# A change to a kernel

A Trainium2 kernel in raw Bass for eight cores. Each change is traced through the code before it is run; then its result is given, and at the end why.

## The inputs

From the reference program:

~~~python
kernel_name = 'mk_prb_d1_jaxref_1024_ab427d'
def setup_inputs(seed: int = 0):
    np.random.seed(seed)
    _w = jnp.asarray
    def _L0_attn_setup():
        import jax, jax.numpy as jnp
        import numpy as np
        import math
        D_MODEL = 1024
        EMB = 1024
        key = jax.random.key(seed)
        ks = jax.random.split(key, 9)
        s = 1.0 / math.sqrt(EMB)
        x = jax.random.normal(ks[0], (4, 2048, EMB), dtype=jnp.float32)
        W1 = jax.random.uniform(ks[1], (EMB, EMB), minval=-s, maxval=s)
        b1 = jax.random.uniform(ks[2], (EMB,), minval=-s, maxval=s)
        W2 = jax.random.uniform(ks[3], (EMB, EMB), minval=-s, maxval=s)
        b2 = jax.random.uniform(ks[4], (EMB,), minval=-s, maxval=s)
        W3 = jax.random.uniform(ks[5], (EMB, EMB), minval=-s, maxval=s)
        b3 = jax.random.uniform(ks[6], (EMB,), minval=-s, maxval=s)
        W4 = jax.random.uniform(ks[7], (EMB, EMB), minval=-s, maxval=s)
        b4 = jax.random.uniform(ks[8], (EMB,), minval=-s, maxval=s)
        return {'x': x, 'W1': W1, 'b1': b1, 'W2': W2, 'b2': b2, 'W3': W3, 'b3': b3, 'W4': W4, 'b4': b4}
    _L0_attn_in = _L0_attn_setup()
    def _L0_ffn_setup():
        import jax, jax.numpy as jnp
        import numpy as np
        OUT_FEATURES = 512
        IN_FEATURES = 512
        def _unfold_tt(G1, G2):
            W = jnp.einsum('abcd,cefg->abefdg', G1, G2)
            return W.reshape(OUT_FEATURES, IN_FEATURES)
        key = jax.random.key(seed)
        ks = jax.random.split(key, 5)
        std = np.sqrt(2.0 / IN_FEATURES).astype(np.float32)
        x = jax.random.normal(ks[0], (8, 4096, 2 * IN_FEATURES), dtype=jnp.float32)
        G1_R = jax.random.uniform(ks[1], (1, 32, 4, 32), jnp.float32, -std, std)
        G2_R = jax.random.uniform(ks[2], (4, 16, 1, 16), jnp.float32, -std, std)
        G1_I = jax.random.uniform(ks[3], (1, 32, 4, 32), jnp.float32, -std, std)
        G2_I = jax.random.uniform(ks[4], (4, 16, 1, 16), jnp.float32, -std, std)
        bias_real = jnp.zeros((OUT_FEATURES,), jnp.float32)
        bias_imag = jnp.zeros((OUT_FEATURES,), jnp.float32)
        return {'x': x, 'G1_R': G1_R, 'G2_R': G2_R, 'G1_I': G1_I, 'G2_I': G2_I, 'bias_real': bias_real, 'bias_imag': bias_imag}
    _L0_ffn_in = _L0_ffn_setup()
    _d = {
        "L0_attn_x": _L0_attn_in["x"],
        "L0_attn_W1": _L0_attn_in["W1"],
        "L0_attn_b1": _L0_attn_in["b1"],
        "L0_attn_W2": _L0_attn_in["W2"],
        "L0_attn_b2": _L0_attn_in["b2"],
        "L0_attn_W3": _L0_attn_in["W3"],
        "L0_attn_b3": _L0_attn_in["b3"],
        "L0_attn_W4": _L0_attn_in["W4"],
        "L0_attn_b4": _L0_attn_in["b4"],
        "L0_ffn_G1_R": _L0_ffn_in["G1_R"],
        "L0_ffn_G2_R": _L0_ffn_in["G2_R"],
        "L0_ffn_G1_I": _L0_ffn_in["G1_I"],
        "L0_ffn_G2_I": _L0_ffn_in["G2_I"],
        "L0_ffn_bias_real": _L0_ffn_in["bias_real"],
        "L0_ffn_bias_imag": _L0_ffn_in["bias_imag"],
    }
    _x0 = _d["L0_attn_x"]
    _d["L0_attn_x"] = jax.random.normal(jax.random.fold_in(jax.random.key(seed), 1), (8, 4096, 1024), dtype=_x0.dtype)
    del _x0
    return _d
~~~

## The kernel

This version passes the check below.

~~~python
import numpy as np
import concourse.bass as bass
import concourse.mybir as mybir
from concourse.bass_utils import run_bass_kernel_spmd
from contextlib import ExitStack
F32 = mybir.dt.float32
BF16 = mybir.dt.bfloat16
AF = mybir.ActivationFunctionType
ALU = mybir.AluOpType
AX = mybir.AxisListType
D = 1024
NCORES = 8
SCALE = 0.03125
T = 4096
NT = T // 128
NTB = T // 512
NGRP = NT // 4
AFOLD = 13
NPE = 8
def build_nc():
    nc = bass.Bass("TRN2", target_bir_lowering=False,
                   dynamic_dma_scratch_size=8192)
    x_d = nc.dram_tensor("x", [T, D], F32, kind="ExternalInput").ap()
    w1_d = nc.dram_tensor("W1", [D, D], F32, kind="ExternalInput").ap()
    b1_d = nc.dram_tensor("b1", [D], F32, kind="ExternalInput").ap()
    w2_d = nc.dram_tensor("W2", [D, D], F32, kind="ExternalInput").ap()
    b2_d = nc.dram_tensor("b2", [D], F32, kind="ExternalInput").ap()
    w3_d = nc.dram_tensor("W3", [D, D], F32, kind="ExternalInput").ap()
    b3_d = nc.dram_tensor("b3", [D], F32, kind="ExternalInput").ap()
    w4_d = nc.dram_tensor("W4", [D, D], F32, kind="ExternalInput").ap()
    b4_d = nc.dram_tensor("b4", [D], F32, kind="ExternalInput").ap()
    g1r_d = nc.dram_tensor("G1R", [1, 32, 4, 32], F32, kind="ExternalInput").ap()
    g2r_d = nc.dram_tensor("G2R", [4, 16, 1, 16], F32, kind="ExternalInput").ap()
    g1i_d = nc.dram_tensor("G1I", [1, 32, 4, 32], F32, kind="ExternalInput").ap()
    g2i_d = nc.dram_tensor("G2I", [4, 16, 1, 16], F32, kind="ExternalInput").ap()
    br_d = nc.dram_tensor("brl", [512], F32, kind="ExternalInput").ap()
    bi_d = nc.dram_tensor("bim", [512], F32, kind="ExternalInput").ap()
    out_d = nc.dram_tensor("out", [T, D], F32, kind="ExternalOutput").ap()
    es = ExitStack()
    E = es.enter_context
    XT = E(nc.sbuf_tensor("XT", [128, 8, T], BF16))
    V = E(nc.sbuf_tensor("V", [128, NT, D], BF16))
    A = E(nc.sbuf_tensor("A", [128, 8, D], BF16))
    Wf = E(nc.sbuf_tensor("Wf", [128, 4, 1536], BF16))
    S = E(nc.sbuf_tensor("S", [128, 2048], F32))
    Et = E(nc.sbuf_tensor("Et", [128, 4096], BF16))
    ET = E(nc.sbuf_tensor("ET", [128, 2, 32, 128], BF16))
    GT = E(nc.sbuf_tensor("GT", [128, 8, 512], BF16))
    xr = E(nc.sbuf_tensor("xr", [128, 2, D], F32))
    cb = E(nc.sbuf_tensor("cb", [128, D], F32))
    ub = E(nc.sbuf_tensor("ub", [128, D], F32))
    XS = E(nc.sbuf_tensor("XS", [128, 4, 128], BF16))
    junk = E(nc.sbuf_tensor("junk", [128, D], BF16))
    b1c = E(nc.sbuf_tensor("b1c", [128, 8], BF16))
    cc = E(nc.sbuf_tensor("cc", [128, 9], F32))
    su = E(nc.sbuf_tensor("su", [128, 1], F32))
    nsc = E(nc.sbuf_tensor("nsc", [128, 1], F32))
    rstd = E(nc.sbuf_tensor("rstd", [128, NT], F32))
    nmr = E(nc.sbuf_tensor("nmr", [128, NT], F32))
    c2 = E(nc.sbuf_tensor("c2", [128, NT], F32))
    mx8 = E(nc.sbuf_tensor("mx8", [128, 8], F32))
    mxv = E(nc.sbuf_tensor("mxv", [128, 1], F32))
    mxr = E(nc.sbuf_tensor("mxr", [128, 1], F32))
    rraw = E(nc.sbuf_tensor("rraw", [128, 1], F32))
    rrow = E(nc.sbuf_tensor("rrow", [128, 1], F32))
    ngm = E(nc.sbuf_tensor("ngm", [128, 1], F32))
    r8 = E(nc.sbuf_tensor("r8", [128, 2, 2], F32))
    rsm = E(nc.sbuf_tensor("rsm", [128, 1], F32))
    rrv = E(nc.sbuf_tensor("rrv", [128, 1], F32))
    xg = [S[:, 0:1024], S[:, 1024:2048], xr[:, 0, :], Et[:, 2048:4096].bitcast(F32)]
    b4_in = xr[:, 1, :]
    bias_in = xr[:, 1, :]
    W3raw = V[:, 8:16, :]
    W4raw = V[:, 16:24, :]
    W2raw = V[:, 24:32, :]
    W2T = XT[:, :, 3072:4096]
    W1raw = A
    W1T = V[:, 24:32, :]
    W3T = XT[:, :, 3072:4096]
    W4half = [W4raw[:, :, 0:512], W4raw[:, :, 512:1024]]
    W34 = ET[:, :, :, :].rearrange("p a b c -> p (a b c)").rearrange("p (k n) -> p k n", k=8)
    ident = XS[:, 0, :]
    bn6 = XS[:, 1, 0:96].bitcast(F32).rearrange("p (s n) -> p s n", s=4)
    bn2 = XS[:, 1, 96:112].bitcast(F32).rearrange("p (s n) -> p s n", s=4)
    vep = XS[:, 1, 112:120].bitcast(F32).unsqueeze(2)
    sd1 = XS[:, 1, 120:128].bitcast(F32).unsqueeze(2)
    xnn = [Et[:, 0:1024], Et[:, 1024:2048]]
    aflat = A[:, :, :].rearrange("p a n -> p (a n)").bitcast(F32)
    g1e = [aflat[:, 512 * ri:512 * (ri + 1)].rearrange("p (q d g) -> p q d g", q=4, d=8)
           for ri in range(2)]
    g2e = [aflat[0:64, 1024 + 128 * ri:1152 + 128 * ri].rearrange("p (d g) -> p d g", d=8)
           for ri in range(2)]
    g1x = [Wf[:, :, 1024 + 256 * ri:1280 + 256 * ri].bitcast(F32)
           .rearrange("p q (b c) -> p q b c", b=32) for ri in range(2)]
    g2x = [junk[:, 128 * ri:128 * (ri + 1)].bitcast(F32).rearrange("p (c e) -> p c e", c=4)
           for ri in range(2)]
    identF = aflat[:, 2432:2560]
    g1n = [aflat[:, 2560 + 32 * ri:2592 + 32 * ri] for ri in range(2)]
    g2n = [aflat[0:64, 2624 + 16 * ri:2640 + 16 * ri] for ri in range(2)]
    bn8 = aflat[0:24, 2656:2784]
    gtf = GT[:, :, :].rearrange("p a n -> p (a n)").bitcast(F32)
    wacc, wtmp = [gtf[:, 1024 * v:1024 * (v + 1)]
                  .rearrange("p (q b e) -> p q b e", q=2, b=32) for v in range(2)]
    rep = ub[:, :].bitcast(BF16).rearrange("p (s j n) -> p s j n", s=2, j=8)
    b2rep = rep[:, 0]
    b3rep = rep[:, 1]
    ring = E(nc.psum_tensor("ring", [128, 2048], F32))
    po = E(nc.psum_tensor("po", [128, 1024], F32))
    pf = E(nc.psum_tensor("pf", [128, 1024], F32))
    bank = [ring[:, 512 * b:512 * (b + 1)] for b in range(4)]
    pt = [bank[b].bitcast(BF16).rearrange("p (j n) -> p j n", j=8) for b in range(2)]
    big = [po, pf]
    obank = [po[:, 0:512], po[:, 512:1024], pf[:, 0:512], pf[:, 512:1024]]
    fold = ([(m, 0) for m in range(4)] + [(8, 0)] + [(m, 0) for m in range(4, 8)]
            + [(8, 1)] + [(m, 1) for m in range(8)])
    last = [pf[:, 0:512], po[:, 512:1024]]
    gps = [bank[2], bank[3]]
    g2ps = [bank[2][:, 0:64], bank[2][:, 64:128]]
    bps = bank[2][:, 128:152]
    def sem(name):
        return E(nc.semaphore(name))
    s_gtp, s_w3tp, s_w34m = sem("gtp"), sem("w3tp"), sem("w34m")
    s_xtp, s_vmm, s_w2tp = sem("xtp"), sem("vmm"), sem("w2tp")
    s_cm, s_am, s_ubm = sem("cm"), sem("am"), sem("ubm")
    s_gmm, s_smm, s_pv, s_pvl = sem("gmm"), sem("smm"), sem("pv"), sem("pvl")
    s_k1, s_k2, s_k3 = sem("k1"), sem("k2"), sem("k3")
    s_pt = [sem("pt0"), sem("pt1")]
    s_idf, s_g1e, s_rep, s_cbe = sem("idf"), sem("g1e"), sem("rep"), sem("cbe")
    s_wdv = sem("wdv")
    s_bns, s_bna, s_vep, s_nmr = sem("bns"), sem("bna"), sem("vep"), sem("nmr")
    s_c, s_ub, s_su, s_c2 = sem("c"), sem("ub"), sem("su"), sem("c2")
    s_smx, s_mxc, s_rraw, s_rrow = sem("smx"), sem("mxc"), sem("rraw"), sem("rrow")
    s_mxr, s_ngm, s_rs = sem("mxr"), sem("ngm"), sem("rs")
    s_add1, s_add2, s_add3 = sem("add1"), sem("add2"), sem("add3")
    s_rr, s_cmb = sem("rr"), sem("cmb")
    s_g2e, s_g1x, s_g2x = sem("g2e"), sem("g1x"), sem("g2x")
    s_ln, s_rstd, s_w34e = sem("ln"), sem("rstd"), sem("w34e")
    s_vev, s_ae, s_gev, s_scp, s_exp = sem("vev"), sem("ae"), sem("gev"), sem("scp"), sem("exp")
    s_id, s_nsc, s_lnap, s_wsum, s_cba = sem("id"), sem("nsc"), sem("lnap"), sem("wsum"), sem("cba")
    s_xs = sem("xs")
    d_g1 = [sem("d_g1r"), sem("d_g1i")]
    d_g2, d_bb, d_bc = sem("d_g2"), sem("d_bb"), sem("d_bc")
    d_w1t = [sem(f"d_w1t{k}") for k in range(4)]
    d_w2 = [sem(f"d_w2{k}") for k in range(4)]
    d_w1 = [sem(f"d_w1{k}") for k in range(4)]
    d_w4a = [sem(f"d_w4a{k}") for k in range(4)]
    d_w4b = sem("d_w4b")
    d_w3 = [sem(f"d_w3{k}") for k in range(8)]
    d_xg = [sem(f"d_xg{k}") for k in range(4)]
    d_xt = [sem("d_xt0"), sem("d_xt1")]
    d_xr = [sem("d_xr0"), sem("d_xr1")]
    d_t = [sem("d_t0"), sem("d_t1")]
    d_out = [sem("d_out0"), sem("d_out1")]
    def step_groups(k):
        w2 = [("w2", k - 1)] if 1 <= k < 9 else []
        return ([("xn", k + 2)] if k + 2 < NPE else []) + w2
    groups = ([("w3", m) for m in range(8)] + [("xn", 0), ("xn", 1)]
              + [g for k in range(NT) for g in step_groups(k)])
    seq = {g: q for q, g in enumerate(groups)}
    def turned(k):
        if k < NPE:
            q = seq["xn", k]
            return s_pt[q % 2], q // 2 + 1
        return d_xt[k % 2], 16 * ((k - NPE) // 2 + 1)
    def rows(k):
        return slice(k * 128, (k + 1) * 128)
    def sync_program(e):
        for ri, g1 in enumerate((g1r_d, g1i_d)):
            e.dma_start(g1n[ri], bass.AP(g1.tensor, 0, [[32, 128], [1, 32]])
                        ).then_inc(d_g1[ri], 16)
        e.wait_ge(d_w4b, 16)
        for k in range(4):
            e.dma_start(xg[k], x_d[rows(k), :]).then_inc(d_xg[k], 16)
        for k in range(NT):
            e.wait_ge(s_lnap, k + 1)
            if k >= NPE:
                if k == 24:
                    e.wait_ge(s_am, 16)
                e.dma_start_transpose(XT[:, :, rows(k)], xnn[k % 2]).then_inc(d_xt[k % 2], 16)
            if k + 4 < NT:
                e.dma_start(xg[k % 4], x_d[rows(k + 4), :]).then_inc(d_xg[k % 4], 16)
            if k in (11, 13, 15, 17):
                p = (k - 11) // 2
                if p == 0:
                    e.wait_ge(s_w2tp, 8)
                e.wait_ge(d_w1[p], 16)
                for m in (2 * p, 2 * p + 1):
                    e.dma_start_transpose(W1T[:, :, rows(m)], W1raw[:, m, :]
                                          ).then_inc(d_w1t[p], 16)
            if k == 22:
                e.dma_start(b4_in, bass.AP(b4_d.tensor, 0, [[0, 128], [1, 1024]])
                            ).then_inc(d_bb, 16)
            elif k == 27:
                e.wait_ge(s_cbe, 1)
                e.dma_start(bias_in[:, 0:512], bass.AP(br_d.tensor, 0, [[0, 128], [1, 512]])
                            ).then_inc(d_bb, 16)
                e.dma_start(bias_in[:, 512:1024], bass.AP(bi_d.tensor, 0, [[0, 128], [1, 512]])
                            ).then_inc(d_bb, 16)
        e.wait_ge(s_lnap, NT)
        e.dma_start(xr[:, 0, :], x_d[rows(0), :]).then_inc(d_xr[0], 16)
        e.wait_ge(s_cbe, 2)
        e.dma_start(xr[:, 1, :], x_d[rows(1), :]).then_inc(d_xr[1], 16)
        for i in range(NT):
            if i == 0:
                e.wait_ge(s_vmm, NT)
            elif i >= 2:
                e.wait_ge(s_pv, i - 1)
            for h in (1, 0):
                e.wait_ge(s_exp, 2 * i + 2 - h)
                e.dma_start_transpose(
                    ET[:, i % 2, 16 * h:16 * h + 16, :],
                    Et[:, 2048 * h:2048 * (h + 1)]).then_inc(d_t[h], 16)
            if i >= 1:
                o = i - 1
                e.wait_ge(s_cmb, o + 1)
                e.dma_start(out_d[rows(o), :], xr[:, o % 2, :]).then_inc(d_out[o % 2], 16)
                if i + 1 < NT:
                    e.wait_ge(d_out[o % 2], 16 * (o // 2 + 1))
                    e.dma_start(xr[:, o % 2, :], x_d[rows(i + 1), :]
                                ).then_inc(d_xr[o % 2], 16)
        o = NT - 1
        for h in range(2):
            e.wait_ge(s_cmb, NT + h)
            e.dma_start(out_d[rows(o), h * 512:(h + 1) * 512],
                        xr[:, o % 2, h * 512:(h + 1) * 512]).then_inc(d_out[o % 2], 16)
        e.wait_ge(d_out[0], 16 * (NT // 2))
        e.wait_ge(d_out[1], 16 * (NT // 2 + 1))
    def gpsimd_program(e):
        def load_pair(dst, src, k, done):
            e.dma_start(dst[:, 2 * k:2 * k + 2, :],
                        src[256 * k:256 * (k + 1), :]
                        .rearrange("(c p) n -> p c n", p=128)).then_inc(done, 16)
        def load_row(m):
            e.dma_start(W3raw[:, m, :], w3_d[rows(m), :]).then_inc(d_w3[m], 16)
        load_row(0)
        e.memset(ident[:, :], 0.0).then_inc(s_id, 1)
        e.wait_ge(s_id, 1)
        e.affine_select(out=ident[:, :], in_=ident[:, :],
                        compare_op=ALU.not_equal, fill=1.0, base=0,
                        pattern=[[-1, 128]], channel_multiplier=1).then_inc(s_id, 1)
        for m in range(1, 4):
            load_row(m)
        for p in range(4):
            load_pair(W4half[0], w4_d[:, 0:512], p, d_w4a[p])
        for m in range(4, 8):
            load_row(m)
        e.dma_start(W4half[1], w4_d[:, 512:1024].rearrange("(c p) n -> p c n", p=128)
                    ).then_inc(d_w4b, 16)
        load_pair(W2raw, w2_d, 0, d_w2[0])
        load_pair(W2raw, w2_d, 1, d_w2[1])
        e.memset(nsc[:, :], -SCALE).then_inc(s_nsc, 1)
        def ln_apply(k):
            e.wait_ge(s_nmr, k + 1)
            if k >= NPE + 2:
                e.wait_ge(d_xt[k % 2], 16 * ((k - NPE) // 2))
            elif k >= 2:
                e.wait_ge(s_xtp, k - 1)
            e.tensor_scalar(xnn[k % 2], xg[k % 4], rstd[:, k:k + 1], nmr[:, k:k + 1],
                            ALU.mult, ALU.add).then_inc(s_lnap, 1)
        for k in range(NT):
            ln_apply(k)
            if k in (1, 2):
                load_pair(W2raw, w2_d, k + 1, d_w2[k + 1])
            elif k in (4, 5, 6, 7):
                if k == 4:
                    e.wait_ge(s_gtp, 4)
                n = k - 4
                load_pair(W1raw, w1_d, n, d_w1[n])
        e.wait_ge(s_wdv, 28)
        e.tensor_tensor(Wf[:, :, 1024:1536], Wf[:, :, 0:512], Wf[:, :, 512:1024],
                        ALU.add).then_inc(s_wsum, 1)
        e.wait_ge(s_wsum, 1)
        e.tensor_tensor(Wf[:, :, 512:1024], Wf[:, :, 512:1024], Wf[:, :, 0:512],
                        ALU.subtract).then_inc(s_wsum, 1)
        e.wait_ge(s_cbe, 2)
        for i in range(NT):
            if i == 0:
                e.wait_ge(*turned(NPE - 2))
                e.wait_ge(*turned(NPE - 1))
                e.wait_ge(*turned(NT - 2))
                e.wait_ge(*turned(NT - 1))
            else:
                e.wait_ge(s_k1, i)
            e.tensor_tensor(XS[:, :, :], XT[:, 0:4, rows(i)], XT[:, 4:8, rows(i)],
                            ALU.add).then_inc(s_xs, 1)
            e.wait_ge(s_rraw, i + 1)
            e.tensor_tensor(xr[:, i % 2, :], xr[:, i % 2, :], cb[:, :],
                            ALU.add).then_inc(s_cba, 1)
    def vector_program(e):
        def stats(k):
            s = k % 4
            e.wait_ge(d_xg[k % 4], 16 * (k // 4 + 1))
            e.bn_stats(bn6[:, s, 0:6], xg[k % 4][:, 0:512]).then_inc(s_bns, 1)
            e.bn_stats(bn6[:, s, 6:12], xg[k % 4][:, 512:1024]).then_inc(s_bns, 1)
            e.wait_ge(s_bns, 2 * k + 2)
            e.bn_aggr(bn2[:, s, :], bn6[:, s, :]).then_inc(s_bna, 1)
            e.wait_ge(s_bna, k + 1)
            e.tensor_scalar_add(vep[:, s, :], bn2[:, s, 1:2], 1e-5).then_inc(s_vep, 1)
        def shift(k):
            e.wait_ge(s_rstd, k + 1)
            e.tensor_scalar(nmr[:, k:k + 1], bn2[:, k % 4, 0:1], rstd[:, k:k + 1], -1.0,
                            ALU.mult, ALU.mult).then_inc(s_nmr, 1)
        def evict_group(g):
            kind, n = g
            if seq[g] % 2:
                return
            e.wait_ge({"w3": s_w3tp, "xn": s_xtp, "w2": s_w2tp}[kind], n + 1)
            dst = {"w3": W3T, "xn": XT, "w2": W2T}[kind]
            e.tensor_copy(dst[:, :, rows(n)], pt[0]).then_inc(s_pt[0], 1)
        def step(k):
            if k + 3 < NT:
                shift(k + 3)
            for g in step_groups(k):
                evict_group(g)
            if k + 4 < NT:
                stats(k + 4)
        def weight_op(n):
            chunk, i = divmod(n, 7)
            ri, qp = divmod(chunk, 2)
            ws = [128, 2, 32, 16]
            qs = slice(2 * qp, 2 * qp + 2)
            if n:
                e.wait_ge(s_wdv, n)
            if i == 0 or i % 2 == 1:
                c = (i + 1) // 2
                e.tensor_tensor(wtmp if i else wacc,
                                g1x[ri][:, qs, :, c].unsqueeze(3).broadcast_to(ws),
                                g2x[ri][:, c, :].unsqueeze(1).unsqueeze(1).broadcast_to(ws),
                                ALU.mult).then_inc(s_wdv, 1)
            else:
                dst = (Wf[:, qs, 512 * ri:512 * (ri + 1)]
                       .rearrange("p q (b e) -> p q b e", b=32))
                e.tensor_tensor(dst if i == 6 else wacc, wacc, wtmp, ALU.add
                                ).then_inc(s_wdv, 1)
        e.wait_ge(s_id, 2)
        e.tensor_copy(identF, ident[:, :]).then_inc(s_idf, 1)
        for ri in range(2):
            e.wait_ge(d_g1[ri], 16)
            e.tensor_copy(g1e[ri], g1n[ri].rearrange("p (q d) -> p q d", q=4)
                          .unsqueeze(3).broadcast_to([128, 4, 8, 16])).then_inc(s_g1e, 1)
        evict_group(("w3", 0))
        evict_group(("w3", 2))
        e.wait_ge(s_gtp, 4)
        for ri in range(2):
            e.tensor_copy(g2x[ri].rearrange("p c e -> p (c e)"), g2ps[ri]).then_inc(s_g2x, 1)
        e.tensor_copy(b1c[:, :], bps[:, 0:8]).then_inc(s_rep, 1)
        for s in range(2):
            e.tensor_copy(rep[:, s], bps[:, 8 * s + 8:8 * s + 16].unsqueeze(2)
                          .broadcast_to([128, 8, 128])).then_inc(s_rep, 1)
        e.wait_ge(s_g2x, 2)
        e.wait_ge(s_g1x, 2)
        for n in range(4):
            weight_op(n)
        evict_group(("w3", 4))
        for n in range(4, 7):
            weight_op(n)
        evict_group(("w3", 6))
        stats(0)
        stats(1)
        shift(0)
        stats(2)
        shift(1)
        evict_group(("xn", 0))
        shift(2)
        stats(3)
        for k in range(NT):
            step(k)
            if k == 10:
                e.wait_ge(s_cm, 1)
                e.tensor_copy(cc[:, :], bank[2][:, 0:9]).then_inc(s_c, 1)
            if 10 <= k < 17:
                weight_op(2 * k - 13)
                weight_op(2 * k - 12)
            elif 17 <= k < 24:
                weight_op(k + 4)
            if k == AFOLD + 8:
                for h in range(2):
                    e.wait_ge(s_ubm, 2)
                    e.tensor_copy(ub[:, 512 * h:512 * (h + 1)], bank[2 + h]).then_inc(s_ub, 1)
                e.wait_ge(s_ub, 2)
                e.reduce_sum(su[:, :], ub[:, :], axis=AX.X).then_inc(s_su, 1)
            if k == 24:
                e.wait_ge(d_bb, 16)
                e.wait_ge(s_w34e, 10)
                e.tensor_add(cb[:, :], cb[:, :], b4_in).then_inc(s_cbe, 1)
            elif k == 28:
                e.wait_ge(d_bb, 48)
                e.wait_ge(s_cbe, 1)
                e.tensor_add(cb[:, :], cb[:, :], bias_in).then_inc(s_cbe, 1)
        e.wait_ge(s_su, 1)
        e.wait_ge(s_nmr, NT)
        e.tensor_scalar(c2[:, :], nmr[:, :], su[:, 0:1], cc[:, 8:9],
                        ALU.mult, ALU.add).then_inc(s_c2, 1)
        def add_k12(i):
            s = i % 2
            e.wait_ge(s_cba, i + 1)
            e.wait_ge(s_k2, i + 1)
            e.tensor_add(xr[:, s, 512:1024], xr[:, s, 512:1024], pf[:, 512:1024]
                         ).then_inc(s_add2, 1)
            e.wait_ge(s_k1, i + 1)
            e.wait_ge(s_add2, i + 1)
            both = xr[:, s, :].rearrange("p (h n) -> p h n", h=2)
            e.tensor_add(both, both, pf[:, 0:512].unsqueeze(1).broadcast_to([128, 2, 512])
                         ).then_inc(s_add1, 1)
        def sub_k3(i):
            s = i % 2
            e.wait_ge(s_k3, i + 1)
            e.wait_ge(s_add1, i + 1)
            e.tensor_sub(xr[:, s, 0:512], xr[:, s, 0:512], pf[:, 512:1024]
                         ).then_inc(s_add3, 1)
        def combine(o):
            e.wait_ge(s_exp, 2 * o + 2)
            e.reduce_sum(rsm[:, :], r8[:, o % 2, :], axis=AX.X).then_inc(s_rs, 1)
            e.wait_ge(s_rs, o + 1)
            e.reciprocal(rrv[:, :], rsm[:, :]).then_inc(s_rr, 1)
            e.wait_ge(s_rr, o + 1)
            e.wait_ge(s_add3, o + 1)
        e.wait_ge(s_nsc, 1)
        e.wait_ge(s_c2, 1)
        for i in range(NT):
            for tb in range(NTB):
                e.wait_ge(s_smm, NTB * i + tb + 1)
                e.reduce_max(mx8[:, tb:tb + 1], bank[tb % 4], axis=AX.X).then_inc(s_smx, 1)
                if tb == (6 if i == 1 else 2) and i >= 1:
                    sub_k3(i - 1)
                if tb == 6:
                    e.wait_ge(d_xr[i % 2], 16 * (i // 2 + 1))
                    e.scalar_tensor_tensor(junk[:, :], xr[:, i % 2, :], 1.0, ub[:, :],
                                           ALU.mult, ALU.mult,
                                           accum_out=rraw[:, :]).then_inc(s_rraw, 1)
                    e.wait_ge(s_rraw, i + 1)
                    e.tensor_scalar(rrow[:, :], rraw[:, :], rstd[:, i:i + 1],
                                    c2[:, i:i + 1], ALU.mult, ALU.add).then_inc(s_rrow, 1)
            e.wait_ge(s_smx, NTB * (i + 1))
            e.reduce_max(mxv[:, :], mx8[:, :], axis=AX.X).then_inc(s_mxc, 1)
            e.wait_ge(s_mxc, i + 1)
            e.wait_ge(s_rrow, i + 1)
            e.tensor_add(mxr[:, :], mxv[:, :], rrow[:, :]).then_inc(s_mxr, 1)
            e.wait_ge(s_mxr, i + 1)
            if i >= 1:
                e.wait_ge(s_exp, 2 * i)
            e.scalar_tensor_tensor(ngm[:, :], mxr[:, :], rrow[:, 0:1], nsc[:, :],
                                   ALU.subtract, ALU.mult).then_inc(s_ngm, 1)
            add_k12(i)
            if i >= 1:
                o = i - 1
                combine(o)
                e.wait_ge(s_pv, o + 1)
                e.scalar_tensor_tensor(xr[:, o % 2, :], po[:, :], rrv[:, 0:1],
                                       xr[:, o % 2, :], ALU.mult, ALU.add).then_inc(s_cmb, 1)
        o = NT - 1
        sub_k3(o)
        combine(o)
        for h in range(2):
            hs = slice(h * 512, (h + 1) * 512)
            e.wait_ge(s_pvl, h + 1)
            e.scalar_tensor_tensor(xr[:, o % 2, hs], last[h], rrv[:, 0:1],
                                   xr[:, o % 2, hs], ALU.mult, ALU.add).then_inc(s_cmb, 1)
    def scalar_program(e):
        def ln_rstd(k):
            e.wait_ge(s_vep, k + 1)
            e.activation(sd1[:, k % 4, :], vep[:, k % 4, :], AF.Ln).then_inc(s_ln, 1)
            e.wait_ge(s_ln, k + 1)
            e.activation(rstd[:, k:k + 1], sd1[:, k % 4, :], AF.Exp,
                         scale=-0.5).then_inc(s_rstd, 1)
        def evict_group(g):
            kind, n = g
            if seq[g] % 2 == 0:
                return
            e.wait_ge({"w3": s_w3tp, "xn": s_xtp, "w2": s_w2tp}[kind], n + 1)
            dst = {"w3": W3T, "xn": XT, "w2": W2T}[kind]
            e.activation(dst[:, :, rows(n)], pt[1], AF.Identity).then_inc(s_pt[1], 1)
        def evict_v(k):
            e.wait_ge(s_vmm, k + 1)
            e.activation(V[:, k, :], big[(k + 1) % 2][:, :], AF.Identity).then_inc(s_vev, 1)
        def step(k):
            if k >= 1:
                evict_v(k - 1)
            for g in step_groups(k):
                evict_group(g)
            if AFOLD <= k < AFOLD + 8:
                for n in (2 * (k - AFOLD), 2 * (k - AFOLD) + 1):
                    e.wait_ge(s_am, n + 1)
                    e.activation(A[:, k - AFOLD, 512 * (n % 2):512 * (n % 2 + 1)],
                                 bank[2 + n % 2], AF.Identity).then_inc(s_ae, 1)
            if k + 4 < NT:
                ln_rstd(k + 4)
        def evict_g(g):
            for c in range(8):
                e.wait_ge(s_gmm, 8 * g + c + 1)
                if c == 0:
                    if g == 0:
                        e.wait_ge(s_wdv, 28)
                        e.wait_ge(s_c, 1)
                    else:
                        e.wait_ge(s_smm, NTB * 4 * g)
                e.activation(GT[:, c, :], bank[c % 4], AF.Identity,
                             bias=cc[:, c:c + 1]).then_inc(s_gev, 1)
        def evict_w34(n0, n1):
            for n in range(n0, n1):
                m, h = fold[n]
                hs = slice(512 * h, 512 * (h + 1))
                e.wait_ge(s_w34m, n + 1)
                e.activation(W34[:, m, hs] if m < 8 else cb[:, hs], obank[n % 4],
                             AF.Identity).then_inc(s_w34e, 1)
        for ri, g2 in enumerate((g2r_d, g2i_d)):
            e.dma_start(g2n[ri], bass.AP(g2.tensor, 0, [[16, 64], [1, 16]])).then_inc(d_g2, 16)
        for s, b_d in enumerate((b1_d, b2_d, b3_d)):
            e.dma_start(bn8[8 * s:8 * s + 8, :], bass.AP(b_d.tensor, 0, [[128, 8], [1, 128]])
                        ).then_inc(d_bc, 16)
        for ri in range(2):
            e.wait_ge(s_gtp, ri + 1)
            e.activation(g1x[ri], gps[ri].rearrange("p (q b c) -> p q b c", q=4, b=32),
                         AF.Identity).then_inc(s_g1x, 1)
        e.wait_ge(d_g2, 32)
        for ri in range(2):
            e.activation(g2e[ri], g2n[ri].unsqueeze(1).broadcast_to([64, 8, 16]),
                         AF.Identity).then_inc(s_g2e, 1)
        evict_group(("w3", 1))
        evict_group(("w3", 3))
        evict_w34(0, 5)
        evict_group(("w3", 5))
        evict_w34(5, 7)
        evict_group(("w3", 7))
        evict_w34(7, 12)
        ln_rstd(0)
        evict_w34(12, 14)
        ln_rstd(1)
        evict_w34(14, 16)
        ln_rstd(2)
        evict_w34(16, 18)
        ln_rstd(3)
        evict_group(("xn", 1))
        for k in range(NT - 1):
            step(k)
            if k == NT - 2:
                evict_g(0)
        evict_v(NT - 2)
        for i in range(NT):
            for tb in range(4):
                e.wait_ge(s_smx, NTB * i + tb + 1)
                if i >= 1 and tb == 0:
                    e.wait_ge(s_exp, 2 * i)
                e.activation(S[:, tb * 512:(tb + 1) * 512], bank[tb],
                             AF.Identity).then_inc(s_scp, 1)
            e.wait_ge(s_ngm, i + 1)
            if i >= 1:
                e.wait_ge(d_t[1], 16 * i)
            e.activation(Et[:, 2048:4096], ring[:, :], AF.Exp, bias=ngm[:, 0:1],
                         scale=SCALE, accum_out=r8[:, i % 2, 1:2]).then_inc(s_exp, 1)
            if i >= 1:
                e.wait_ge(d_t[0], 16 * i)
            e.wait_ge(s_scp, 4 * i + 4)
            e.activation(Et[:, 0:2048], S[:, :], AF.Exp, bias=ngm[:, 0:1],
                         scale=SCALE, accum_out=r8[:, i % 2, 0:1]).then_inc(s_exp, 1)
            if i == 0:
                evict_v(NT - 1)
            if i % 4 == 3 and i + 1 < NT:
                evict_g(i // 4 + 1)
    def tensor_program(e):
        def turn(g):
            kind, n = g
            q = seq[g]
            if kind == "xn":
                e.wait_ge(s_lnap, n + 1)
                src, done = xnn[n % 2], s_xtp
            else:
                d_w, raw, done = {"w3": (d_w3[n], W3raw, s_w3tp),
                                  "w2": (d_w2[n // 2], W2raw, s_w2tp)}[kind]
                e.wait_ge(d_w, 16)
                src = raw[:, n, :]
            if q >= 2:
                e.wait_ge(s_pt[q % 2], q // 2)
            for j in range(8):
                tp = e.transpose(pt[q % 2][:, j, :], src[:, rows(j)], ident[:, :])
            tp.then_inc(done, 1)
        def v_half(k, h):
            if h == 0:
                e.wait_ge(*turned(k))
                if k == 0:
                    e.wait_ge(s_w34e, 18)
                else:
                    e.wait_ge(s_vev, k - 1)
            for j in range(8):
                mm = e.matmul(big[(k + 1) % 2][:, h * 512:(h + 1) * 512],
                              XT[:, j, rows(k)], W34[:, j, h * 512:(h + 1) * 512],
                              start=(j == 0), stop=(j == 7))
            if h == 1:
                mm.then_inc(s_vmm, 1)
        def g_group(g):
            for c in range(8):
                if c >= 4:
                    e.wait_ge(s_gev, 8 * g + c - 3)
                elif g >= 1:
                    e.wait_ge(s_exp, 2 * (4 * g - 1) + 1)
                elif c == 0:
                    e.wait_ge(s_ae, 16)
                    for k in (0, 1):
                        e.wait_ge(s_pt[k], (len(groups) - 1 - k) // 2 + 1)
                    e.wait_ge(s_ub, 2)
                for k in range(8):
                    mm = e.matmul(bank[c % 4], A[:, k, rows(c)],
                                  XT[:, k, g * 512:(g + 1) * 512],
                                  start=(k == 0), stop=(k == 7))
                mm.then_inc(s_gmm, 1)
        e.wait_ge(s_idf, 1)
        for ri in range(2):
            e.wait_ge(s_g1e, ri + 1)
            for q in range(4):
                mm = e.matmul(gps[ri][:, rows(q)],
                              g1e[ri][:, q].rearrange("p d g -> p (d g)"), identF,
                              start=True, stop=True)
            mm.then_inc(s_gtp, 1)
        for m in range(4):
            turn(("w3", m))
        e.wait_ge(d_bc, 48)
        e.wait_ge(s_g1x, 1)
        e.matmul(bps, bn8, identF[0:24, 0:24], start=True, stop=True).then_inc(s_gtp, 1)
        e.wait_ge(s_g2e, 2)
        for ri in range(2):
            mm = e.matmul(g2ps[ri], g2e[ri].rearrange("p d g -> p (d g)"), identF[0:64, 0:64],
                          start=True, stop=True)
        mm.then_inc(s_gtp, 1)
        for p in range(4):
            e.wait_ge(d_w4a[p], 16)
            for m in range(4):
                if p == 0:
                    e.wait_ge(s_pt[m % 2], m // 2 + 1)
                for j in (2 * p, 2 * p + 1):
                    mm = e.matmul(obank[m], W3T[:, j, rows(m)], W4half[0][:, j, :],
                                  start=(j == 0), stop=(j == 7))
                if p == 3:
                    mm.then_inc(s_w34m, 1)
        def fold34(n0, n1):
            for n in range(n0, n1):
                m, h = fold[n]
                if h == 1:
                    e.wait_ge(d_w4b, 16)
                if m < 8:
                    e.wait_ge(s_pt[m % 2], m // 2 + 1)
                else:
                    e.wait_ge(s_rep, 3)
                e.wait_ge(s_w34e, n - 3)
                for j in range(8):
                    mm = e.matmul(obank[n % 4],
                                  W3T[:, j, rows(m)] if m < 8 else b3rep[:, j, :],
                                  W4half[h][:, j, :], start=(j == 0), stop=(j == 7))
                mm.then_inc(s_w34m, 1)
        turn(("w3", 4))
        fold34(4, 5)
        turn(("w3", 5))
        fold34(5, 6)
        turn(("w3", 6))
        fold34(6, 7)
        turn(("w3", 7))
        fold34(7, 16)
        turn(("xn", 0))
        fold34(16, 17)
        turn(("xn", 1))
        fold34(17, 18)
        def small_c():
            for b in range(2):
                e.wait_ge(s_pt[b], (len(groups) - 1 - b) // 2 + 1)
            for m in range(8):
                for j in range(8):
                    e.matmul(bank[2][:, m:m + 1], W2T[:, j, rows(m)], b1c[:, j:j + 1],
                             start=(j == 0), stop=(j == 7))
            for j in range(8):
                mm = e.matmul(bank[2][:, 8:9], b2rep[:, j, :], b1c[:, j:j + 1],
                              start=(j == 0), stop=(j == 7))
            mm.then_inc(s_cm, 1)
        def a_block(m):
            e.wait_ge(d_w1t[m // 2], 32)
            for h in range(2):
                if m >= 1:
                    e.wait_ge(s_ae, 2 * m + h - 1)
                elif h == 0:
                    e.wait_ge(s_c, 1)
                for j in range(8):
                    mm = e.matmul(bank[2 + h], W1T[:, j, rows(m)],
                                  W2T[:, j, h * 512:(h + 1) * 512],
                                  start=(j == 0), stop=(j == 7))
                mm.then_inc(s_am, 1)
        def u_row():
            for h in range(2):
                e.wait_ge(s_ae, 15 + h)
                for j in range(8):
                    mm = e.matmul(bank[2 + h], b2rep[:, j, :],
                                  W1T[:, j, h * 512:(h + 1) * 512],
                                  start=(j == 0), stop=(j == 7))
                mm.then_inc(s_ubm, 1)
        for k in range(NT - 1):
            for g in step_groups(k):
                turn(g)
            if AFOLD <= k < AFOLD + 8:
                a_block(k - AFOLD)
            if k == NT - 2:
                g_group(0)
            v_half(k, 0)
            v_half(k, 1)
            if k == 9:
                small_c()
            elif k == AFOLD + 7:
                u_row()
        def scores(i, blocks):
            for tb in blocks:
                if i == 0 and tb == NTB - 1:
                    e.wait_ge(*turned(NT - 2))
                    e.wait_ge(*turned(NT - 1))
                if tb == 0 and i % 4 == 0:
                    e.wait_ge(s_gev, 8 * (i // 4) + 8)
                if tb >= 4:
                    e.wait_ge(s_scp, 4 * i + tb - 3)
                elif tb == 0 and i % 4 != 0:
                    e.wait_ge(s_exp, 2 * (i - 1) + 1)
                for c in range(8):
                    mm = e.matmul(bank[tb % 4], GT[:, c, rows(i % 4)],
                                  XT[:, c, tb * 512:(tb + 1) * 512],
                                  start=(c == 0), stop=(c == 7))
                mm.then_inc(s_smm, 1)
        def ffn12(i):
            if i == 0:
                e.wait_ge(s_wsum, 2)
                e.wait_ge(s_vev, NT - 1)
            else:
                e.wait_ge(s_add3, i)
            for c in range(4):
                mm = e.matmul(pf[:, 512:1024], XT[:, c, rows(i)], Wf[:, c, 512:1024],
                              start=(c == 0), stop=(c == 3))
            mm.then_inc(s_k2, 1)
            e.wait_ge(s_xs, i + 1)
            if i >= 1:
                e.wait_ge(s_add1, i)
            for c in range(4):
                mm = e.matmul(pf[:, 0:512], XS[:, c, :], Wf[:, c, 0:512],
                              start=(c == 0), stop=(c == 3))
            mm.then_inc(s_k1, 1)
        def ffn3(i):
            e.wait_ge(s_add2, i + 1)
            for c in range(4):
                mm = e.matmul(pf[:, 512:1024], XT[:, 4 + c, rows(i)], Wf[:, c, 1024:1536],
                              start=(c == 0), stop=(c == 3))
            mm.then_inc(s_k3, 1)
        def values(i, h):
            if h == 1:
                if i == 0:
                    e.wait_ge(s_vev, NT)
                else:
                    e.wait_ge(s_cmb, i)
            e.wait_ge(d_t[h], 16 * (i + 1))
            for tj in range(16 * h, 16 * h + 16):
                for v in range(2):
                    mm = e.matmul(po[:, v * 512:(v + 1) * 512], ET[:, i % 2, tj, :],
                                  V[:, tj, v * 512:(v + 1) * 512],
                                  start=(tj == 16), stop=(tj == 15))
            if h == 0:
                mm.then_inc(s_pv, 1)
        for i in range(NT):
            scores(i, range(4))
            if i == 1:
                ffn3(0)
            scores(i, range(4, NTB))
            if i == 0:
                v_half(NT - 1, 0)
                v_half(NT - 1, 1)
            ffn12(i)
            if i >= 1:
                values(i - 1, 1)
                ffn3(i)
            if i % 4 == 3 and i + 1 < NT:
                g_group(i // 4 + 1)
            if i >= 1:
                values(i - 1, 0)
        e.wait_ge(s_add1, NT)
        e.wait_ge(d_t[1], 16 * NT)
        e.wait_ge(d_t[0], 16 * NT)
        for h in range(2):
            if h == 1:
                e.wait_ge(s_cmb, NT - 1)
            for tj in range(32):
                mm = e.matmul(last[h], ET[:, 1, tj, :], V[:, tj, h * 512:(h + 1) * 512],
                              start=(tj == 0), stop=(tj == 31))
            mm.then_inc(s_pvl, 1)
    with nc.Block() as block:
        block.sync(sync_program)
        block.gpsimd(gpsimd_program)
        block.vector(vector_program)
        block.tensor(tensor_program)
        block.scalar(scalar_program)
    es.close()
    nc.finalize()
    return nc
def kernel(L0_attn_x, L0_attn_W1, L0_attn_b1, L0_attn_W2, L0_attn_b2,
           L0_attn_W3, L0_attn_b3, L0_attn_W4, L0_attn_b4,
           L0_ffn_G1_R, L0_ffn_G2_R, L0_ffn_G1_I, L0_ffn_G2_I,
           L0_ffn_bias_real, L0_ffn_bias_imag):
    x = np.ascontiguousarray(np.asarray(L0_attn_x, dtype=np.float32))
    assert x.shape == (NCORES, T, D)
    c32 = lambda a: np.ascontiguousarray(np.asarray(a, dtype=np.float32))
    shared = {
        "W1": c32(L0_attn_W1), "b1": c32(L0_attn_b1),
        "W2": c32(L0_attn_W2), "b2": c32(L0_attn_b2),
        "W3": c32(L0_attn_W3), "b3": c32(L0_attn_b3),
        "W4": c32(L0_attn_W4), "b4": c32(L0_attn_b4),
        "G1R": c32(L0_ffn_G1_R), "G2R": c32(L0_ffn_G2_R),
        "G1I": c32(L0_ffn_G1_I), "G2I": c32(L0_ffn_G2_I),
        "brl": c32(L0_ffn_bias_real), "bim": c32(L0_ffn_bias_imag),
    }
    nc = build_nc()
    in_maps = [dict(shared, x=np.ascontiguousarray(x[b])) for b in range(NCORES)]
    res = run_bass_kernel_spmd(nc, in_maps, core_ids=list(range(NCORES)))
    out = np.stack([res.results[b]["out"] for b in range(NCORES)], axis=0)
    return out.astype(np.float32)
~~~

## The check

Each version is built for the chip and then run in the instruction-level simulator with its race detector on. The run must end, and the outputs must be finite and agree with the reference within bounds. A version can fail by a data race, a semaphore race, a deadlock, NaN or inf, wrong values, a read of memory that it has not written, or a refusal by the build. The simulator fills memory that was never written with NaN and refuses most reads of bytes that still belong to an earlier tile.

## Change 1, to the kernel above

~~~diff
--- before.py
+++ after.py
@@ -508,15 +508,15 @@
         for s, b_d in enumerate((b1_d, b2_d, b3_d)):
             e.dma_start(bn8[8 * s:8 * s + 8, :], bass.AP(b_d.tensor, 0, [[128, 8], [1, 128]])
                         ).then_inc(d_bc, 16)
-        for ri in range(2):
-            e.wait_ge(s_gtp, ri + 1)
-            e.activation(g1x[ri], gps[ri].rearrange("p (q b c) -> p q b c", q=4, b=32),
-                         AF.Identity).then_inc(s_g1x, 1)
         e.wait_ge(d_g2, 32)
         for ri in range(2):
             e.activation(g2e[ri], g2n[ri].unsqueeze(1).broadcast_to([64, 8, 16]),
                          AF.Identity).then_inc(s_g2e, 1)
         evict_group(("w3", 1))
+        for ri in range(2):
+            e.wait_ge(s_gtp, ri + 1)
+            e.activation(g1x[ri], gps[ri].rearrange("p (q b c) -> p q b c", q=4, b=32),
+                         AF.Identity).then_inc(s_g1x, 1)
         evict_group(("w3", 3))
         evict_w34(0, 5)
         evict_group(("w3", 5))
@@ -604,6 +604,8 @@
                                   start=(k == 0), stop=(k == 7))
                 mm.then_inc(s_gmm, 1)
         e.wait_ge(s_idf, 1)
+        turn(("w3", 0))
+        turn(("w3", 1))
         for ri in range(2):
             e.wait_ge(s_g1e, ri + 1)
             for q in range(4):
@@ -611,8 +613,8 @@
                               g1e[ri][:, q].rearrange("p d g -> p (d g)"), identF,
                               start=True, stop=True)
             mm.then_inc(s_gtp, 1)
-        for m in range(4):
-            turn(("w3", m))
+        turn(("w3", 2))
+        turn(("w3", 3))
         e.wait_ge(d_bc, 48)
         e.wait_ge(s_g1x, 1)
         e.matmul(bps, bn8, identF[0:24, 0:24], start=True, stop=True).then_inc(s_gtp, 1)
~~~

### Trace

1. Hunks, in order.
   - Scalar queue: the two g1x evictions (read `gps` banks 2 and 3, write Wf columns 1024:1536, wait s_gtp, raise s_g1x) move below the `g2e` activations and `evict_group(("w3", 1))`.
   - Tensor queue: `turn(("w3", 0))` and `turn(("w3", 1))` move ahead of the g1 matmuls. They touch banks 0 and 1, d_w3[0], d_w3[1] and s_w3tp.
   - Tensor queue: the loop over four turns shrinks to turns 2 and 3, still after the g1 matmuls.

2. Is everything turn 0 reads written by then? `e.wait_ge(s_idf, 1)` stands before it. Vector raises s_idf after `e.wait_ge(s_id, 2)`, so ident holds both the memset and the affine_select. The raw row is guarded by `e.wait_ge(d_w, 16)` on d_w3[0], and turn 1 uses d_w3[1]. Each has one DMA of 16 on its own semaphore. For q = 0 and 1 there is no s_pt wait, and none is needed: banks 0 and 1 have no earlier user. The rows come from gpsimd `load_row`, issued without waiting on Tensor.

3. Does s_w3tp still count in order? Turns run 0, 1, 2, 3 and each raises it by one on its last transpose. Vector's eviction of 0 waits for 1, Scalar's eviction of 1 waits for 2, Vector's eviction of 2 waits for 3, and Scalar's eviction of 3 waits for 4. Tensor is the only incrementer, and the Trainium skill's TensorE page has matmuls completing in program order. The counts name the right turns.

4. Can Tensor stall for ever at turns 2 or 3?
   - Turn 2 (q = 2) waits s_pt[0] >= 1. Vector's eviction of 0 follows identF, which needs s_id >= 2, and two g1e copies, which need only d_g1 from the head of the sync queue.
   - Turn 3 (q = 3) waits s_pt[1] >= 1. Scalar's eviction of 1 now needs d_g2 >= 32 from its own DMAs and s_w3tp >= 2, both available without s_gtp.
   - The g1 matmuls wait s_g1e 1 and 2. Vector issues those copies before `evict_group(("w3", 0))`, so it does not wait on Tensor first.
   
   No cycle here.

5. After turn 3 Tensor waits d_bc 48 and s_g1x >= 1. Scalar reaches g1x[0] after evicting 1 and needs s_gtp >= 1, raised before turn 2. Scalar's eviction of 3 is after g1x, but Tensor's first need of it is s_pt[1] >= 2 in the W34 part, p = 0, m = 3. By then s_w3tp is 4 and s_gtp is 4. Vector's eviction of 2 precedes its `e.wait_ge(s_gtp, 4)`, and turn 4 waits s_pt[0] >= 2. All satisfiable.

6. Does a PSUM conflict open on bank 2 or 3? `bps` and `g2ps[0]`, `g2ps[1]` overwrite columns 0:152 of bank 2, which g1x[0] reads. The wait s_g1x >= 1 still names exactly g1x[0], as ri = 0 is first. g1x[1] reads bank 3 under s_gtp >= 2, and no early matmul writes bank 3 after the g1 matmuls of ri = 1. Vector reads bank 2 after s_gtp 4, when the Scalar read is over. While Tensor writes banks 2 and 3, Vector and Scalar read banks 0 and 1, which are different banks. Turns 2 and 3 write bank 0 and 1 only after s_pt.

7. Bank 3's next writer is `a_block(0)`, h = 1, behind s_c >= 1. Vector raises that after passing `e.wait_ge(s_g1x, 2)`, so the later g1x[1] read is covered.

8. Do the earlier g2e writes land on live bytes? In aflat, g1e fills 0:1024, g2e 1024:1280, identF 2432:2560, g1n 2560:2624, g2n 2624:2656 and bn8 2656:2784. They are disjoint. Input is guarded by `e.wait_ge(d_g2, 32)` and the matmuls by `e.wait_ge(s_g2e, 2)`. The W1 load over A waits s_gtp >= 4, after every reader: g1e, g2e and bn8 matmuls, which also read identF, g1n through s_g1e, and g2n through s_g2e.

9. Eviction 1 writes W3T, inside XT rows 3072:4096, earlier than before. Nothing reads those bytes before the s_pt waits of the fold, and W2T and the x turns come much later. The late g1x write to Wf 1024:1536 meets its reader at Vector's s_g1x >= 2; the gpsimd sum over it waits s_wdv 28.

10. Weighing: no operand or shape changed, only order. The riskiest spot is the bank 2 overwrite behind g1x[0], closed by `e.wait_ge(s_g1x, 1)`; the riskiest cycle, turn 3 against Scalar, is broken because eviction 1 now stands before the s_gtp waits. A pass is forecast.

Verdict before the run: it passes the check (chance of passing: 96 in 100).

### Result

The version passed the check. It also gave the right result on a Trainium2 chip.

## Why change 1 passed

A near version failed with a data race:

~~~text
RaceCondition: Single-core race (core 0)
READ(XS) without proper synchronization with prior op WRITE(XS) which is Pool instruction #7, but this READ is only synchronized with Pool instructions through #4.
Prior Instruction I-451 :  PL TensorScalarAffineSelect out=[dt.bfloat16@XS_set:[[512, 128], [1, 128]]] in=[R[Pool_val_1065353216_452], dt.bfloat16@XS_set:[[512, 128], [1, 128]]] base=0 pattern=[[-1, 128]] channel_multiplier=1 compare_op=AluOpType.not_equal fill_value=nan  update:S[id]++1
[cut]
~~~

From that version to this one:

~~~diff
--- before.py
+++ after.py
@@ -604,7 +604,7 @@
                                   start=(k == 0), stop=(k == 7))
                 mm.then_inc(s_gmm, 1)
+        e.wait_ge(s_idf, 1)
         turn(("w3", 0))
         turn(("w3", 1))
-        e.wait_ge(s_idf, 1)
         for ri in range(2):
             e.wait_ge(s_g1e, ri + 1)
~~~

The change sends `turn(("w3", 0))` to the front of Tensor's queue, and its transposes read `ident`, which is `XS[:, 0, :]`. Pool fills those bytes with a memset and an affine_select, the latter raising s_id to 2. Vector copies ident under `e.wait_ge(s_id, 2)` and raises s_idf. Tensor's `e.wait_ge(s_idf, 1)` stays above turns 0 and 1, so every ident read follows both Pool writes.

The near version puts that wait below the two turns. Its message names a READ(XS) against Pool instruction #7, the TensorScalarAffineSelect that raises `S[id]`, with ordering only through #4. The reader is likely turn 0's transpose, behind its wait on d_w3[0], whose `load_row(0)` Pool issues before the memset. That semaphore proves the W3 row has landed and says nothing about ident. In the kernel before the change, the same wait preceded the g1 matmuls and all the turns.

The deciding rule is in the code and the message: a read of bytes that another engine wrote needs a wait that leads back to the last write of those bytes. The rest holds too: `e.wait_ge(s_g1x, 1)` still guards the overwrite of bank 2. The version passed the simulator and was right on the chip.

The trace in hindsight. Step 2 decided it, by following s_idf back to s_id 2; the near version confirms that this wait matters.

Step 10 is false in "broken because eviction 1 now stands before the s_gtp waits": both g1 matmul groups stand before turn 3, so s_gtp reaches 2 without it, and Scalar could evict 1 after g1x with no cycle (not run).

Step 6 is false in "Vector and Scalar read banks 0 and 1": Scalar's g1x can also read bank 2 while Tensor writes bank 3, and bank 3 while `bps` is written. The banks still differ, so the step's result holds.

The pass settles the doubts about deadlock and about banks 2 and 3. No step used left-out lines.

To carry over. When a transpose moves to the front of the Tensor queue, check that a wait above it leads back to the last write of the identity as well as to the load of its data.
